# A change to a kernel

A Trainium2 kernel in raw Bass. Each change is traced through the code before it is run; then its result is given, and at the end why.

## The inputs

From the reference program:

~~~python
kernel_name = 'mk_adaln_attn_ffn_d1_seqx_r8_0e911f'
~~~

The reference program's inputs, by name, type and shape:

~~~text
x: float32 [32, 32, 128]
itok_B_0_15: int32 [32]
itok_B_0_2: int32 [32]
L0_cond_weights: float32 [16, 128, 128]
L0_cond_b: float32 [16, 128]
L0_attn_time_decay: float32 [128]
L0_attn_time_first: float32 [128]
L0_attn_time_mix_key: float32 [1, 1, 128]
L0_attn_time_mix_value: float32 [1, 1, 128]
L0_attn_time_mix_receptance: float32 [1, 1, 128]
L0_attn_w_key: float32 [128, 128]
L0_attn_w_value: float32 [128, 128]
L0_attn_w_receptance: float32 [128, 128]
L0_attn_w_output: float32 [128, 128]
L0_attn_rms_key: float32 [128]
L0_attn_rms_value: float32 [128]
L0_attn_rms_receptance: float32 [128]
L0_attn_rms_output: float32 [128]
L0_cond2_W1: float32 [128, 32]
L0_cond2_b1: float32 [32]
L0_cond2_v: float32 [32]
L0_ffn_shared_gate: float32 [128, 352]
L0_ffn_shared_up: float32 [128, 352]
L0_ffn_shared_down: float32 [352, 128]
L0_ffn_routed_gate: float32 [7, 128, 352]
L0_ffn_routed_up: float32 [7, 128, 352]
L0_ffn_routed_down: float32 [7, 352, 128]
L0_ffn_Wr: float32 [128, 7]
L0_ffn_routing_bias: float32 [7]
~~~

## The kernel

This version passes the check below. Parts that the changes do not touch are left out, as marked.

~~~python
from contextlib import ExitStack
import concourse.bass as bass
from concourse import mybir
ALU = mybir.AluOpType
ACT = mybir.ActivationFunctionType
AX_X = mybir.AxisListType.X
F32 = mybir.dt.float32
F32R = mybir.dt.float32r
BF16 = mybir.dt.bfloat16
I32 = mybir.dt.int32
P = 128
B, T, D = 32, 32, 128
SUBJECTS = 16
GATHER = {"vector": (0, 7), "scalar": (7, 13), "gpsimd": (13, 16)}
TILES = B * T // P
HALVES = 2
HB = B // HALVES
HT = TILES // HALVES
N = HB * T
TP = T + 1
HID = 352
CH = [(0, 128), (128, 128), (256, HID - 256)]
NCH = len(CH)
E_ROUTED = 7
E_ALL = E_ROUTED + 1
A_DIM = 32
GU = 2 * HID
PACK = GU + NCH * D
ROUND = 12582912.0
RMS_EPS = 1e-8
TINY = 1e-5
WIDE = 128
BIG = 1e30
COL = {n: i for i, n in enumerate(
    ["decay", "first", "mix_k", "mix_v", "mix_r", "rms_k", "rms_v", "rms_r", "rms_o"])}
def adaln_attention_ffn(nc, x, x_t, subject, prompt_type, cond, cols, attn_w, w1, b1_v,
                        router_w, router_b, experts, out):
    ctx = ExitStack()
    with ctx:
        def sb(name, shape, dt=F32):
            return ctx.enter_context(nc.sbuf_tensor(name, shape, dt))
        def sem(name):
            return ctx.enter_context(nc.semaphore(name))
        x_tok = sb("x_tok", [P, TILES, D])
        x_ch = sb("x_ch", [P, B, T])
        subj = sb("subj", [1, B], I32)
        ptype_i = sb("ptype_i", [P, TILES], I32)
        cond_w = sb("cond_w", [P, B, D + 1])
        vec = sb("vec", [P, len(COL)])
        aw = sb("aw", [P, 4, D])
        w1_sb = sb("w1_sb", [P, A_DIM])
        b1v = sb("b1v", [A_DIM, 2])
# ... lines 53 to 57 left out
        ident = sb("ident", [P, P])
        ones = sb("ones", [P, P])
        zeros = sb("zeros", [P, N], BF16)
        zero_col = sb("zero_col", [P, 1])
# ... lines 62 to 76 left out
        scan_w = sb("scan_w", [P, HB, TP])
        abs_sum = sb("abs_sum", [P, 4])
        w_mean = sb("w_mean", [P, 4])
        w_scale = sb("w_scale", [P, 4])
        w_back = sb("w_back", [P, 4])
        w_round = sb("w_round", [P, 4, D])
        w_clip = sb("w_clip", [P, 4, D])
        w_q = sb("w_q", [P, 4, D], BF16)
        h_pad = sb("h_pad", [P, HALVES, HB, TP])
        shifted = sb("shifted", [P, HALVES, 3, N])
# ... lines 87 to 114 left out
        blocks = sb("blocks", [P, HALVES, HT, P])
        y = x_ch[:].rearrange("p (h b) t -> p h (b t)", h=HALVES)
        y_hi = sb("y_hi", [P, HALVES, N], F32R)
        y_lo = sb("y_lo", [P, HALVES, N], F32R)
# ... lines 119 to 126 left out
        yw_lo = [sb(f"yw_lo{i}", [P, N], F32R) for i in range(2)]
        silu, hid = mixed[:, 0, 0:2, :], mixed[:, 1, 0:2, :]
        hid_hi = [sb(f"hid_hi{i}", [P, N], F32R) for i in range(NCH)]
        hid_lo = [sb(f"hid_lo{i}", [P, N], F32R) for i in range(NCH)]
        acc_sb = square[:, :, 0, :]
        final = weighted[:].rearrange("p h m n -> p (h m n)")[:, 0:TILES * D].rearrange(
            "p (n d) -> p n d", n=TILES)
        ps = [ctx.enter_context(nc.psum_tensor(f"ps{i}", [P, 512], F32)) for i in range(8)]
        gate_ps, up_ps, bc_ps, acc_ps = ps[0:2], ps[2:4], ps[4:6], ps[6:8]
        def tiles(ap):
            return ap.rearrange("p (n c) -> p n c", n=HT)
        def steps(ap):
            return ap.rearrange("p (b t) -> p b t", t=T)
        def lane(ap, n):
            return ap.broadcast_to([P, n])
        names = """in_subj in_xt in_vec in_aw in_small in_x in_type in_cond stored
            const_ready zeros_ready zero_ready ident_ready one_less_done decay_done log_w_ready scan_ready abs_ready
            tot_ready w_q_ready back_ready penalty_ready count_ready ptype_ready
            h_ps h_ready shift_ready mix_ready square_ready weighted_ready weighted_r weighted_t sumsq_ready
            meansq_ready rms_ready scale_ready scale_bc quant_ready proj_ready back_bc back_sb
            k_ready eps_ready val_ready newv_ready e2v_ready r_ready exp_r_ready dec_arg_ready new_arg_ready dec_ready new_ready
            old_arg_ready new_u_arg_ready e1_ready e2_ready tau_ready alpha_ready old_v_ready numerator_ready o_ready sq_o wo_ready wo_t sumsq_o meansq_o rms_o scale_o
            bc_o quant_o out_ps x2_ready x2_t_ps x2_t_ready w1_ps tanh_ready score_ps
            soft_arg exp_s blocks_ready pooled_ps y_ready y_hi_ready y_split logit_ps
            exp_l route_ready vec_step pool_step pool_in
            weight_split column_ready expert_used bc_ready yw_ready yw_hi_ready yw_split gu_ready silu_ready
            hid_ready hid_hi_ready hid_split acc_ready acc_out out_t out_ready""".split()
        s = {n: sem(n) for n in names}
        gathered = {k: sem("gathered_" + k) for k in GATHER}
        table = "a subject's number is a row of the table of subjects"
        def gather(name, engine, eng, copy, between=lambda: None):
            first, end = GATHER[name]
            eng.wait_ge(s["in_subj"], 16)
            who = [nc.values_load_multi_w_load_instructions(
                subj[0:1, half * HB + first:half * HB + end], engines=[engine], min_val=0,
                max_val=SUBJECTS - 1, skip_runtime_bounds_check_because=table)[1]
                for half in range(HALVES)]
            eng.wait_ge(s["in_cond"], 16)
            for half in range(HALVES):
                if half:
                    between()
                for k in range(end - first):
                    b = half * HB + first + k
                    copy(cond_w[:, b:b + 1, :], cond_all[:, bass.ds(who[half][k], 1), :]
                         ).then_inc(gathered[name], 1)
        expert_in = [sem(f"expert_in{b}") for b in range(2)]
        block = ctx.enter_context(nc.Block())
        @block.sync
        def _(sp):
            sp.dma_start(subj[:], subject).then_inc(s["in_subj"], 16)
            sp.dma_start(cond_all[:].rearrange("p s d -> p (s d)"), cond).then_inc(s["in_cond"], 16)
            sp.dma_start(aw[:].rearrange("p m d -> p (m d)"), attn_w).then_inc(s["in_aw"], 16)
            sp.dma_start(x_ch[:].rearrange("p b t -> p (b t)"), x_t).then_inc(s["in_xt"], 16)
            for g in range(4):
                sp.dma_start(ptype_i[32 * g:32 * g + 32, :],
                             prompt_type[g:g + 1, :].broadcast_to([32, TILES])
                             ).then_inc(s["in_type"], 16)
            sp.dma_start(x_tok[:], x.rearrange("b t d -> (b t) d").rearrange("(n p) d -> p n d", p=P)
                         ).then_inc(s["in_x"], 16)
            sp.dma_start(w1_sb[:], w1).then_inc(s["in_small"], 16)
            sp.dma_start(b1v[:], b1_v).then_inc(s["in_small"], 16)
            sp.dma_start(wr[:, 0:E_ROUTED], router_w).then_inc(s["in_small"], 16)
            sp.dma_start(rbias[:], router_b.broadcast_to([P, E_ROUTED])).then_inc(s["in_small"], 16)
            for k, (first, end) in GATHER.items():
                sp.wait_ge(gathered[k], HALVES * (end - first))
            for e in range(2):
                sp.dma_start(raw[:, e, :], experts[e]).then_inc(expert_in[e], 16)
            with sp.Fori(0, E_ALL // 2 - 1) as i:
                for b in range(2):
                    sp.wait_ge(s["weight_split"], i * 2 + (b + 1))
                    sp.dma_start(raw[:, b, :], experts[bass.ds(i * 2 + (b + 2), 1)].rearrange(
                        "e p n -> p (e n)")).then_inc(expert_in[b], 16)
            sp.wait_ge(s["out_ready"], 1)
            o_v = out.rearrange("b t d -> (b t) d").rearrange("(n p) d -> p n d", p=P)
            sp.dma_start(o_v[:, 0:HT, :], final[:, 0:HT, :]).then_inc(s["stored"], 16)
            sp.wait_ge(s["out_ready"], 2)
            sp.dma_start(o_v[:, HT:, :], final[:, HT:, :]).then_inc(s["stored"], 16)
            sp.wait_ge(s["stored"], 32)
        @block.gpsimd
        def _(pool):
            step = [0]
            def then(ins):
                step[0] += 1
                ins.then_inc(s["pool_step"], 1)
                pool.wait_ge(s["pool_step"], step[0])
# ... lines 212 to 214 left out
            pool.affine_select(out=ident[:], in_=ident[:], compare_op=ALU.not_equal, fill=1.0, base=0,
                               pattern=[[-1, P]], channel_multiplier=1).then_inc(s["ident_ready"], 1)
            pool.memset(ones[:], 1.0).then_inc(s["const_ready"], 1)
            pool.memset(zero_col[:], 0.0).then_inc(s["const_ready"], 1)
            pool.memset(wr[:, E_ROUTED:], 0.0).then_inc(s["const_ready"], 1)
            pool.memset(neg_half[:], -0.5).then_inc(s["const_ready"], 1)
            pool.memset(h_pad[:, :, :, 0:1], 0.0).then_inc(s["const_ready"], 1)
            pool.memset(k_pad[:, :, :, 0:1], 0.0).then_inc(s["const_ready"], 1)
            pool.memset(dec_pad[:, :, :, 0:1], 0.0).then_inc(s["const_ready"], 1)
            pool.memset(new_pad[:, :, :, 0:1], 0.0).then_inc(s["const_ready"], 1)
            pool.memset(newv_pad[:, :, :, 0:1], 0.0).then_inc(s["const_ready"], 1)
            pool.memset(blocks[:], 0.0).then_inc(s["const_ready"], 1)
            pool.wait_ge(s["const_ready"], 10)
            for g in range(4):
                then(pool.iota(diff[32 * g:32 * g + 32, :], pattern=[[1, T]], base=0,
                               channel_multiplier=-1, allow_small_or_imprecise_dtypes=True))
            then(pool.iota(rank[:], pattern=[[-1, E_ROUTED]], base=E_ROUTED, channel_multiplier=0,
                           allow_small_or_imprecise_dtypes=True))
            then(pool.tensor_scalar(below[:], diff[:], 0.0, None, ALU.is_le))
            then(pool.tensor_scalar(above[:], diff[:], 0.0, None, ALU.is_ge))
            then(pool.tensor_tensor(other[:], below[:], above[:], ALU.add))
            then(pool.tensor_scalar(other[:], other[:], -1.0, 2.0, ALU.mult, ALU.add))
            gather("gpsimd", mybir.EngineType.Pool, pool, pool.tensor_copy)
            pool.wait_ge(s["in_type"], 64)
            then(pool.tensor_copy(ptype[:], ptype_i[:]))
            then(pool.tensor_scalar(is_kind[:, 0, :], ptype[:], 0.0, None, ALU.is_equal))
            then(pool.tensor_scalar(is_kind[:, 1, :], ptype[:], 1.0, None, ALU.is_equal))
            then(pool.tensor_tensor(is_kind[:, 2, :], is_kind[:, 0, :], is_kind[:, 1, :], ALU.add))
            then(pool.tensor_scalar(is_kind[:, 2, :], is_kind[:, 2, :], -1.0, 1.0, ALU.mult, ALU.add))
            shape = [P, TILES, T]
            def term(dst, kind, rows):
                then(pool.tensor_tensor(dst[:], is_kind[:, kind, :].unsqueeze(2).broadcast_to(shape),
                                        rows[:].unsqueeze(1).broadcast_to(shape), ALU.mult))
# ... lines 248 to 252 left out
            pool.tensor_scalar(penalty[:], mask[:], BIG, -BIG, ALU.mult, ALU.add
                               ).then_inc(s["penalty_ready"], 1)
            for half in range(HALVES):
                pool.wait_ge(s["mix_ready"], 3 * half + 3)
# ... lines 257 to 259 left out
            for half in range(HALVES):
                pool.wait_ge(s["meansq_ready"], half + 1)
                pool.tensor_tensor(stat[:, half, 1, :], stat[:, half, 0, :], neg_half[:], ALU.pow
                                   ).then_inc(s["rms_ready"], 1)
            def minus(dst, a, b, done):
                pool.tensor_tensor(dst, a, b, ALU.subtract).then_inc(s[done], 1)
            def wkv_args(half):
                old, new = eps[:, half, :, 0:T], eps[:, half, :, 1:TP]
                pool.wait_ge(s["eps_ready"], half + 1)
                minus(steps(dec_arg[:, half, :]), old, new, "dec_arg_ready")
                minus(steps(new_arg[:, half, :]), k_pad[:, half, :, 1:TP], new, "new_arg_ready")
                pool.wait_ge(s["tau_ready"], half + 1)
                minus(steps(arg[:, half, 0, :]), old, steps(tau[:, half, :]), "old_arg_ready")
            def values(half):
                pool.wait_ge(s["new_ready"], half + 1)
                pool.wait_ge(s["val_ready"], half + 1)
                pool.tensor_tensor(newv_pad[:, half, :, 1:TP], new_pad[:, half, :, 1:TP],
                                   steps(val[:, half, :]), ALU.mult).then_inc(s["newv_ready"], 1)
                pool.wait_ge(s["e2_ready"], half + 1)
                pool.tensor_tensor(prod[:, half, 2, :], e12[:, half, 1, :], val[:, half, :], ALU.mult
                                   ).then_inc(s["e2v_ready"], 1)
            def numerator(half):
                pool.wait_ge(s["e1_ready"], half + 1)
                pool.wait_ge(s["alpha_ready"], half + 1)
                pool.tensor_tensor(steps(prod[:, half, 1, :]), steps(e12[:, half, 0, :]),
                                   alpha[:, half, :, 0:T], ALU.mult).then_inc(s["old_v_ready"], 1)
                pool.wait_ge(s["old_v_ready"], half + 1)
                pool.wait_ge(s["e2v_ready"], half + 1)
                pool.tensor_tensor(prod[:, half, 1, :], prod[:, half, 1, :], prod[:, half, 2, :],
                                   ALU.add).then_inc(s["numerator_ready"], 1)
# ... lines 290 to 299 left out
            def split(e, pair, b):
                w = raw[:, b, :]
                pool.wait_ge(expert_in[b], (pair + 1) * 16)
                pool.tensor_tensor(w_hi[b][:], w, zero_col[:].broadcast_to([P, PACK]), ALU.add).then_inc(s["pool_in"], 1)
                pool.wait_ge(s["pool_in"], e + 1)
                pool.tensor_tensor(w_lo[b][:], w, w_hi[b][:].bitcast(F32), ALU.subtract
                                   ).then_inc(s["weight_split"], 1)
# ... lines 307 to 313 left out
        def _(act):
            act.dma_start(vec[:], cols).then_inc(s["in_vec"], 16)
            act.wait_ge(s["in_vec"], 16)
            act.activation(decay[:], vec[:, 0:1], ACT.Exp).then_inc(s["decay_done"], 1)
            gather("scalar", mybir.EngineType.Activation, act,
                   lambda o, x: act.activation(o, x, ACT.Copy))
            def per_half(f):
                for half in range(HALVES):
                    f(half)
            def shift(half):
                act.wait_ge(s["h_ready"], half + 1)
                act.wait_ge(s["one_less_done"], 1)
                for m in range(3):
                    act.activation(steps(shifted[:, half, m, :]), h_pad[:, half, :, 0:T], ACT.Identity,
                                   scale=one_less[:, m:m + 1]).then_inc(s["shift_ready"], 1)
            def squares(half):
                for m in range(3):
                    act.wait_ge(s["mix_ready"], 3 * half + m + 1)
                    act.activation(square[:, half, m, :], mixed[:, half, m, :], ACT.Square
                                   ).then_inc(s["square_ready"], 1)
# ... lines 334 to 336 left out
            def backs(half):
                for m in range(3):
                    act.wait_ge(s["back_bc"], 3 * half + m + 1)
                    act.activation(back[:, half, m, :], ps[4 * half][:], ACT.Copy
                                   ).then_inc(s["back_sb"], 1)
            per_half(backs)
            def exps(half):
                act.wait_ge(s["dec_arg_ready"], half + 1)
# ... lines 345 to 356 left out
                act.activation(exp_r[:, half, :], rec[:, half, :], ACT.Exp, scale=-1.0
                               ).then_inc(s["exp_r_ready"], 1)
            per_half(exps)
            def weigh_o(half):
                act.wait_ge(s["o_ready"], half + 1)
                act.activation(square[:, half, 0, :], mixed_o[:, half, :], ACT.Square
                               ).then_inc(s["sq_o"], 1)
                act.activation(weighted[:, half, 0, :], mixed_o[:, half, :], ACT.Identity,
                               scale=vec[:, 8:9]).then_inc(s["wo_ready"], 1)
            per_half(weigh_o)
            def x2_copy(half):
                act.wait_ge(s["x2_t_ps"], half + 1)
                act.activation(x2_t[:, half, :], ps[4 * half + 1][:], ACT.Copy
                               ).then_inc(s["x2_t_ready"], 1)
            def score_tanh(half):
                act.wait_ge(s["w1_ps"], half + 1)
                act.wait_ge(s["in_small"], 64)
                act.activation(tanh_t[:, half, :], ps[4 * half + 2][0:A_DIM, :], ACT.Tanh,
                               bias=b1v[:, 0:1]).then_inc(s["tanh_ready"], 1)
            def softmax(half):
                act.wait_ge(s["soft_arg"], half + 1)
                act.activation(soft[:, half], scores[:, half], ACT.Exp).then_inc(s["exp_s"], 1)
# ... lines 379 to 384 left out
            def y_copy(half):
                act.wait_ge(s["pooled_ps"], half + 1)
                act.activation(y[:, half, :], ps[4 * half + 1][:], ACT.Copy).then_inc(s["y_ready"], 1)
                act.activation(y_hi[:, half, :], ps[4 * half + 1][:], ACT.Copy
                               ).then_inc(s["y_hi_ready"], 1)
            per_half(y_copy)
            act.activation(yw_hi[1][:], ps[5][:], ACT.Copy).then_inc(s["y_hi_ready"], 1)
            act.wait_ge(s["yw_ready"], 2)
            act.activation(gate_e[:, 1], gate_e[:, 0], ACT.Exp, scale=-1.0).then_inc(s["exp_l"], 1)
            def yw_high(n, b):
                act.wait_ge(s["yw_ready"], n + 1)
                act.activation(yw_hi[b][:], yw, ACT.Copy).then_inc(s["yw_hi_ready"], 1)
            def chunk(q, b, c):
                rows = CH[c][1]
                act.wait_ge(s["gu_ready"], q + 1)
                act.activation(silu[0:rows, b, :], gate_ps[b][0:rows, :], ACT.Silu
                               ).then_inc(s["silu_ready"], 1)
            def high(q, b, c):
                rows = CH[c][1]
                act.wait_ge(s["hid_ready"], q + 1)
                act.activation(hid_hi[c][0:rows, :], hid[0:rows, b, :], ACT.Copy
                               ).then_inc(s["hid_hi_ready"], 1)
# ... lines 407 to 410 left out
            def body(i, last):
                for u in range(4):
                    for c in range(NCH):
                        k = NCH * u + c
                        if not (last and u == 3):
                            chunk(i * (4 * NCH) + (k + 3), (k + 3) % 2, c)
                        if last and u == 3 and c == 0:
                            act.wait_ge(s["acc_ready"], 1)
                        if not (last and u == 3 and c > 0):
                            high(i * (4 * NCH) + (k + 2), k % 2, (c + 2) % NCH)
                        if c == 0 and not (last and u >= 2):
                            yw_high(i * 4 + (u + 2), u % 2)
            with act.Fori(0, E_ALL // 2 - 1) as i:
                body(i, False)
            body(E_ALL // 2 - 1, True)
            for half in range(HALVES):
                act.wait_ge(*((s["acc_ready"], 1) if half == 0 else (s["expert_used"], E_ALL)))
                act.activation(acc_sb[:, half, :], acc_ps[half][:], ACT.Copy).then_inc(s["acc_out"], 1)
        @block.vector
        def _(v):
            step = [0]
            def then(ins):
                step[0] += 1
                ins.then_inc(s["vec_step"], 1)
                v.wait_ge(s["vec_step"], step[0])
            def weight_sums():
                v.wait_ge(s["in_aw"], 16)
                v.tensor_reduce(abs_sum[:], aw[:], AX_X, ALU.add, apply_absolute_value=True
                                ).then_inc(s["abs_ready"], 1)
            def note(ins):
                step[0] += 1
                ins.then_inc(s["vec_step"], 1)
                return step[0]
            gather("vector", mybir.EngineType.DVE, v, v.tensor_copy, weight_sums)
            v.wait_ge(s["in_vec"], 16)
            v.tensor_scalar(one_less[:], vec[:, 2:5], -1.0, 1.0, ALU.mult, ALU.add
                            ).then_inc(s["one_less_done"], 1)
            v.wait_ge(s["decay_done"], 1)
            v.tensor_scalar(log_w[:], decay[:], -1.0, None, ALU.mult).then_inc(s["log_w_ready"], 1)
            v.wait_ge(s["log_w_ready"], 1)
            v.wait_ge(s["const_ready"], 10)
            then(v.tensor_scalar(scan_w[:, :, 1:TP], h_pad[:, 0, :, 0:1].broadcast_to([P, HB, T]),
                                 log_w[:, 0:1], None, ALU.add))
            v.memset(scan_w[:, :, 0:1], -BIG).then_inc(s["scan_ready"], 1)
            v.wait_ge(s["tot_ready"], 1)
            then(v.tensor_scalar(w_mean[:], ps[7][:, 0:4], 1.0 / (D * D), TINY, ALU.mult, ALU.max))
            then(v.reciprocal(w_scale[:], w_mean[:]))
            v.tensor_scalar(w_back[:], w_mean[:], 1.0 / 127.0, None, ALU.mult).then_inc(s["back_ready"], 1)
            for m in range(4):
                last = v.tensor_scalar(w_round[:, m, :], aw[:, m, :], w_scale[:, m:m + 1], ROUND,
                                       ALU.mult, ALU.add)
            then(last)
            then(v.tensor_scalar(w_clip[:], w_round[:], -ROUND, 1.0, ALU.add, ALU.min))
            v.tensor_scalar(w_q[:], w_clip[:], -1.0, None, ALU.max).then_inc(s["w_q_ready"], 1)
            def per_half(f):
                for half in range(HALVES):
                    f(half)
            def h_out(half):
                v.wait_ge(s["h_ps"], half + 1)
                v.tensor_tensor(h_pad[:, half, :, 1:TP], steps(ps[4 * half][:]),
                                cond_w[:, half * HB:(half + 1) * HB, D:D + 1].broadcast_to([P, HB, T]),
                                ALU.add).then_inc(s["h_ready"], 1)
            def mix(half):
                v.wait_ge(s["h_ready"], half + 1)
                for m in range(3):
                    v.wait_ge(s["shift_ready"], 3 * half + m + 1)
                    v.scalar_tensor_tensor(out=steps(mixed[:, half, m, :]), in0=h_pad[:, half, :, 1:TP],
                                           scalar=vec[:, 2 + m:3 + m], in1=steps(shifted[:, half, m, :]),
                                           op0=ALU.mult, op1=ALU.add).then_inc(s["mix_ready"], 1)
            def weigh(half):
                for m in range(2):
                    v.wait_ge(s["mix_ready"], 3 * half + m + 1)
                    v.tensor_scalar(weighted[:, half, m, :], mixed[:, half, m, :], vec[:, 5 + m:6 + m],
                                    None, ALU.mult).then_inc(s["weighted_ready"], 1)
            h_out(0)
            mix(0)
            h_out(1)
            weigh(0)
            mix(1)
            weigh(1)
            def mean_squares(half, n, sumsq, meansq_sem):
                v.wait_ge(sumsq[0], half + 1)
                v.tensor_scalar(stat[:, half, 0, 0:n], sumsq[1], 1.0 / D, RMS_EPS, ALU.mult, ALU.add
                                ).then_inc(meansq_sem, 1)
            def peaks(half, n, turned):
                for m in range(n // HT):
                    v.wait_ge(turned, n // HT * half + m + 1)
                    last = v.tensor_reduce(stat[:, half, 2, HT * m:HT * m + HT],
                                           tiles(ps[4 * half + 1 + m][:]), AX_X, ALU.max,
                                           apply_absolute_value=True)
                then(last)
            def scale_rows(half, n, rms_sem, back_w, done):
                st = stat[:, half]
                v.wait_ge(rms_sem, half + 1)
                then(v.tensor_tensor(st[:, 3, 0:n], st[:, 2, 0:n], st[:, 1, 0:n], ALU.mult))
                then(v.tensor_scalar(st[:, 4, 0:n], st[:, 3, 0:n], TINY, None, ALU.max))
                then(v.reciprocal(st[:, 5, 0:n], st[:, 4, 0:n]))
                v.scalar_tensor_tensor(out=st[:, 6, 0:n], in0=st[:, 1, 0:n], scalar=127.0,
                                       in1=st[:, 5, 0:n], op0=ALU.mult, op1=ALU.mult).then_inc(done, 1)
                v.tensor_tensor(st[:, 7, 0:n].rearrange("p (m n) -> p m n", n=HT),
                                st[:, 4, 0:n].rearrange("p (m n) -> p m n", n=HT), back_w,
                                ALU.mult).then_inc(done, 1)
            v.wait_ge(s["back_ready"], 1)
            for half in range(HALVES):
                mean_squares(half, 3 * HT, (s["sumsq_ready"], ps[4 * half][:, 0:3 * HT]),
                             s["meansq_ready"])
                peaks(half, 3 * HT, s["weighted_t"])
            for half in range(HALVES):
                scale_rows(half, 3 * HT, s["rms_ready"],
                           w_back[:, 0:3].unsqueeze(2).broadcast_to([P, 3, HT]), s["scale_ready"])
            def quantise(half):
                got = [0] * 3
                for m in range(4):
                    if m < 3:
                        v.wait_ge(s["scale_bc"], 3 * half + m + 1)
                        v.wait_ge(*((s["weighted_ready"], 2 * half + m + 1) if m < 2 else
                                    (s["weighted_r"], half + 1)))
                        got[m] = note(v.tensor_tensor(scaled[:, half, m, :], weighted[:, half, m, :],
                                                      ps[4 * half + 1 + m][:], ALU.mult))
                    if m:
                        v.wait_ge(s["vec_step"], got[m - 1])
                        v.tensor_scalar(quant[:, half, m - 1, :], scaled[:, half, m - 1, :], ROUND, -ROUND,
                                        ALU.add, ALU.add).then_inc(s["quant_ready"], 1)
            per_half(quantise)
            def wkv_args(half):
                v.wait_ge(s["proj_ready"], 3 * half + 1)
# ... lines 537 to 542 left out
                v.tensor_tensor_scan(eps[:, half].rearrange(flat), scan_w[:].rearrange(flat),
                                     k_pad[:, half].rearrange(flat), 0.0, ALU.add, ALU.max
                                     ).then_inc(s["eps_ready"], 1)
                v.wait_ge(s["eps_ready"], half + 1)
                old, k = eps[:, half, :, 0:T], k_pad[:, half, :, 1:TP]
                v.scalar_tensor_tensor(out=steps(tau[:, half, :]), in0=k, scalar=vec[:, 1:2], in1=old,
                                       op0=ALU.add, op1=ALU.max).then_inc(s["tau_ready"], 1)
                v.wait_ge(s["tau_ready"], half + 1)
                v.scalar_tensor_tensor(out=steps(arg[:, half, 1, :]), in0=k, scalar=vec[:, 1:2],
# ... lines 552 to 557 left out
                v.tensor_tensor(val[:, half, :], ps[4 * half + 2][:], back[:, half, 1, :], ALU.mult
                                ).then_inc(s["val_ready"], 1)
            per_half(wkv_args)
            def wkv_sums(half):
                flat = "p b t -> p (b t)"
# ... lines 563 to 583 left out
            def wkv_quotient(half, divisor):
                pr = prod[:, half]
                v.wait_ge(s["vec_step"], divisor)
                then(v.reciprocal(pr[:, 0, :], pr[:, 3, :]))
                v.wait_ge(s["numerator_ready"], half + 1)
                v.tensor_tensor(mixed_o[:, half, :], pr[:, 1, :], pr[:, 0, :], ALU.mult
                                ).then_inc(s["o_ready"], 1)
            def mean_squares_o(half):
                mean_squares(half, HT, (s["sumsq_o"], ps[4 * half][:, 0:HT]), s["meansq_o"])
            def scale_rows_o(half):
                scale_rows(half, HT, s["rms_o"], w_back[:, 3:4].unsqueeze(2).broadcast_to([P, 1, HT]),
                           s["scale_o"])
            def quantise_o(half):
                v.wait_ge(s["bc_o"], half + 1)
                then(v.tensor_tensor(scaled[:, half, 0, :], weighted[:, half, 0, :],
                                     ps[4 * half + 2][:], ALU.mult))
                v.tensor_scalar(quant[:, half, 0, :], scaled[:, half, 0, :], ROUND, -ROUND,
                                ALU.add, ALU.add).then_inc(s["quant_o"], 1)
            def residual(half):
                v.wait_ge(s["out_ps"], half + 1)
                v.wait_ge(s["in_x"], 16)
                for n in range(HT):
                    t = half * HT + n
                    last = v.scalar_tensor_tensor(out=x2[:, t, :], in0=ps[4 * half + 3][:, n * D:(n + 1) * D],
                                                  scalar=stat[:, half, 7, n:n + 1], in1=x_tok[:, t, :],
                                                  op0=ALU.mult, op1=ALU.add)
                last.then_inc(s["x2_ready"], 1)
# ... lines 611 to 621 left out
            quantise_o(1)
            v.wait_ge(s["penalty_ready"], 1)
            v.tensor_reduce(count[:], mask[:], AX_X, ALU.add).then_inc(s["count_ready"], 1)
            def soft_in(half):
                v.wait_ge(s["score_ps"], half + 1)
                for g in range(4):
                    r = slice(32 * g, 32 * g + 32)
                    last = v.tensor_tensor(scores[r, half], tiles(ps[4 * half][:])[r, :, 32 * g:32 * g + 32],
                                           penalty[r, half * HT:(half + 1) * HT, :], ALU.add)
                then(last)
                then(v.tensor_reduce(row[:, half, 0, :], scores[:, half], AX_X, ALU.max))
                v.tensor_tensor(scores[:, half], scores[:, half],
                                row[:, half, 0, :].unsqueeze(2).broadcast_to([P, HT, T]), ALU.subtract
                                ).then_inc(s["soft_arg"], 1)
            def soft_out(half):
                v.wait_ge(s["exp_s"], half + 1)
                v.wait_ge(s["count_ready"], 1)
                then(v.tensor_reduce(row[:, half, 1, :], soft[:, half], AX_X, ALU.add))
                then(v.tensor_tensor(row[:, half, 2, :], row[:, half, 1, :],
# ... lines 641 to 652 left out
            def y_low(half):
                v.wait_ge(s["y_hi_ready"], half + 1)
                v.tensor_tensor(y_lo[:, half, :], y[:, half, :], y_hi[:, half, :].bitcast(F32),
                                ALU.subtract).then_inc(s["y_split"], 1)
# ... lines 657 to 659 left out
            def over(k):
                return gt[:, k, :].unsqueeze(2).broadcast_to(wide)
# ... lines 662 to 669 left out
            v.wait_ge(s["exp_l"], 1)
            then(v.tensor_scalar(ge[:, 2], ge[:, 1], 1.0, None, ALU.add))
            then(v.reciprocal(ge[:, 3], ge[:, 2]))
            def largest(k, probs):
                then(v.tensor_reduce(gt[:, k, :], ge[:, probs], AX_X, ALU.max))
                then(v.tensor_tensor(ge[:, 4], ge[:, probs], over(k), ALU.is_equal))
                then(v.tensor_tensor(ge[:, 4], ge[:, 4], rk, ALU.mult))
                then(v.tensor_reduce(gt[:, 2 + k, :], ge[:, 4], AX_X, ALU.max))
                then(v.tensor_tensor(ge[:, 5 + 2 * k], rk, over(2 + k), ALU.is_equal))
            def route_weights():
                then(v.tensor_tensor(gt[:, 4, :], gt[:, 0, :], gt[:, 1, :], ALU.add))
                then(v.reciprocal(gt[:, 5, :], gt[:, 4, :]))
                v.tensor_tensor(gt[:, 6, :], gt[:, 0, :], gt[:, 5, :], ALU.mult)
                then(v.tensor_tensor(gt[:, 7, :], gt[:, 1, :], gt[:, 5, :], ALU.mult))
                v.tensor_tensor(ge[:, 5], ge[:, 5], over(6), ALU.mult)
                then(v.tensor_tensor(ge[:, 7], ge[:, 7], over(7), ALU.mult))
                v.tensor_tensor(route[:], ge[:, 5], ge[:, 7], ALU.add).then_inc(s["route_ready"], 1)
                v.wait_ge(s["route_ready"], 1)
            def yw_product(n, b):
                v.wait_ge(s["bc_ready"], n - 1)
                v.wait_ge(s["yw_split"], n - 1)
                v.tensor_tensor(yw, y[:, b, :], bc_ps[b][:], ALU.mult).then_inc(s["yw_ready"], 1)
            def yw_low(n, b):
                v.wait_ge(s["yw_hi_ready"], n - 1)
                v.tensor_tensor(yw_lo[b][:], yw, yw_hi[b][:].bitcast(F32), ALU.subtract
                                ).then_inc(s["yw_split"], 1)
            def product(q, b, c):
                rows = CH[c][1]
                v.wait_ge(s["silu_ready"], q + 1)
                if not isinstance(q, int) or q > 1:
                    v.wait_ge(s["hid_split"], q - 1)
                v.tensor_tensor(hid[0:rows, b, :], silu[0:rows, b, :], up_ps[b][0:rows, :], ALU.mult
                                ).then_inc(s["hid_ready"], 1)
            def low(q, b, c):
                rows = CH[c][1]
                v.wait_ge(s["hid_hi_ready"], q + 1)
                v.tensor_tensor(hid_lo[c][0:rows, :], hid[0:rows, b, :],
                                hid_hi[c][0:rows, :].bitcast(F32), ALU.subtract
                                ).then_inc(s["hid_split"], 1)
            def column(e, half):
                v.tensor_copy(route_col[:, half, :].unsqueeze(2),
                              route[:, half * HT:(half + 1) * HT, bass.ds(e - 1, 1)]
                              ).then_inc(s["column_ready"], 1)
# ... lines 713 to 737 left out
            with v.Fori(0, E_ALL // 2 - 1) as i:
                body(i, False)
            body(E_ALL // 2 - 1, True)
            for half in range(HALVES):
                v.wait_ge(s["out_t"], half + 1)
                v.tensor_tensor(final[:, half * HT:(half + 1) * HT, :], tiles(ps[half][:]),
                                x2[:, half * HT:(half + 1) * HT, :], ALU.add
                                ).then_inc(s["out_ready"], 1)
        @block.tensor
        def _(pe):
            def per_half(f):
                for half in range(HALVES):
                    f(half)
            def spread(bank, column):
                for n in range(HT):
                    last = pe.transpose(bank[:, n * P:(n + 1) * P], lane(column(n), P), ident[:])
                return last
            def keep_warm(bank, count):
                for _ in range(count):
                    pe.matmul(bank[:], zeros[:, 0:P], zeros[:], start=True, stop=True)
            pe.wait_ge(s["zeros_ready"], 1)
            keep_warm(ps[6], 18)
            pe.wait_ge(s["abs_ready"], 1)
            pe.wait_ge(s["const_ready"], 10)
            pe.matmul(ps[7][:, 0:4], ones[:], abs_sum[:], start=True, stop=True).then_inc(s["tot_ready"], 1)
            pe.wait_ge(s["in_xt"], 16)
            def cond_product(half):
                for k, (first, end) in GATHER.items():
                    pe.wait_ge(gathered[k], (half + 1) * (end - first))
                for j in reversed(range(HB)):
                    b, j0 = half * HB + j, max(0, j + 1 - WIDE // T)
                    last = pe.matmul(ps[4 * half][:, j0 * T:(j + 1) * T], cond_w[:, b, 0:D],
                                     x_ch[:, half * HB + j0:b + 1, :], start=True, stop=True)
                last.then_inc(s["h_ps"], 1)
            per_half(cond_product)
            pe.wait_ge(s["ident_ready"], 1)
            pe.wait_ge(s["back_ready"], 1)
            def sum_squares(bank, column, squares):
                for n in range(HT):
                    at = column + n
                    last = pe.matmul(bank[:, at:at + WIDE], squares[:, n * P:(n + 1) * P],
                                     ones[:, 0:WIDE], start=True, stop=True)
                return last
            def turn(half):
                for m in range(3):
                    pe.wait_ge(s["square_ready"], 3 * half + m + 1)
                    last = sum_squares(ps[4 * half], m * HT, square[:, half, m, :])
                    if m == 2:
                        last.then_inc(s["sumsq_ready"], 1)
                    pe.wait_ge(*((s["weighted_ready"], 2 * half + m + 1) if m < 2 else
                                 (s["weighted_r"], half + 1)))
                    for n in range(HT):
                        last = pe.transpose(ps[4 * half + 1 + m][:, n * P:(n + 1) * P],
                                            weighted[:, half, m, n * P:(n + 1) * P], ident[:])
                    last.then_inc(s["weighted_t"], 1)
            per_half(turn)
            def scale_out(half):
                pe.wait_ge(s["scale_ready"], 2 * half + 2)
                for m in range(3):
                    spread(ps[4 * half + 1 + m],
                           lambda n: stat[:, half, 6, m * HT + n:m * HT + n + 1]
                           ).then_inc(s["scale_bc"], 1)
            per_half(scale_out)
            def project(half):
                pe.wait_ge(s["w_q_ready"], 1)
                for m in range(3):
                    if m:
                        pe.wait_ge(s["back_sb"], 3 * half + m)
                    spread(ps[4 * half], lambda n: stat[:, half, 7, m * HT + n:m * HT + n + 1]
                           ).then_inc(s["back_bc"], 1)
                    pe.wait_ge(s["quant_ready"], 3 * half + m + 1)
                    pe.matmul(ps[4 * half + 1 + m][:], w_q[:, m, :], quant[:, half, m, :],
                              start=True, stop=True).then_inc(s["proj_ready"], 1)
            per_half(project)
            def turn_o(half):
                pe.wait_ge(s["sq_o"], half + 1)
                sum_squares(ps[4 * half], 0, square[:, half, 0, :]).then_inc(s["sumsq_o"], 1)
                pe.wait_ge(s["wo_ready"], half + 1)
                for n in range(HT):
                    last = pe.transpose(ps[4 * half + 1][:, n * P:(n + 1) * P],
                                        weighted[:, half, 0, n * P:(n + 1) * P], ident[:])
                last.then_inc(s["wo_t"], 1)
            def scale_out_o(half):
                pe.wait_ge(s["scale_o"], 2 * half + 2)
                spread(ps[4 * half + 2], lambda n: stat[:, half, 6, n:n + 1]).then_inc(s["bc_o"], 1)
            def project_o(half):
                pe.wait_ge(s["quant_o"], half + 1)
                for n in range(HT):
                    last = pe.matmul(ps[4 * half + 3][:, n * D:(n + 1) * D],
                                     quant[:, half, 0, n * P:(n + 1) * P], w_q[:, 3, :],
                                     start=True, stop=True)
                last.then_inc(s["out_ps"], 1)
            def x2_turn(half):
                pe.wait_ge(s["x2_ready"], half + 1)
                for n in range(HT):
                    last = pe.transpose(ps[4 * half + 1][:, n * P:(n + 1) * P], x2[:, half * HT + n, :],
                                        ident[:])
                last.then_inc(s["x2_t_ps"], 1)
            def score(half):
                pe.wait_ge(s["in_small"], 64)
                pe.wait_ge(s["x2_t_ready"], half + 1)
                pe.matmul(ps[4 * half + 2][0:A_DIM, :], w1_sb[:], x2_t[:, half, :], start=True, stop=True
                          ).then_inc(s["w1_ps"], 1)
            def score_rows(half):
                pe.wait_ge(s["tanh_ready"], half + 1)
                pe.matmul(ps[4 * half][:], b1v[:, 1:2].broadcast_to([A_DIM, P]), tanh_t[:, half, :],
                          start=True, stop=True).then_inc(s["score_ps"], 1)
            def pooled(half):
                pe.wait_ge(s["blocks_ready"], half + 1)
                for n in range(HT):
                    last = pe.matmul(ps[4 * half + 1][:, n * P:(n + 1) * P], x2[:, half * HT + n, :],
                                     blocks[:, half, n, :], start=True, stop=True)
                last.then_inc(s["pooled_ps"], 1)
            turn_o(0)
            scale_out_o(0)
            keep_warm(ps[7], 8)
            project_o(0)
            turn_o(1)
            x2_turn(0)
            score(0)
            scale_out_o(1)
            project_o(1)
            score_rows(0)
            x2_turn(1)
            score(1)
            score_rows(1)
            pooled(0)
            keep_warm(ps[6], 4)
            for half in range(HALVES):
                pe.matmul(acc_ps[half][:], zeros[:, 0:P], zeros[:], start=True, stop=False,
                          skip_group_check=True)
            pooled(1)
            def logits(half):
                pe.wait_ge(s["y_ready"], half + 1)
                if half == 0:
                    pe.wait_ge(s["soft_arg"], 2)
                for n in range(HT):
                    at = (half * HT + n) * E_ROUTED
                    last = pe.matmul(ps[4][:, at:at + WIDE], y[:, half, n * P:(n + 1) * P], wr[:],
                                     start=True, stop=True)
                last.then_inc(s["logit_ps"], 1)
            per_half(logits)
            def spread_route(n, half):
                pe.wait_ge(s["column_ready"], n - 1)
                spread(bc_ps[half], lambda t: route_col[:, half, t:t + 1]).then_inc(s["bc_ready"], 1)
            def three(bank, lhs, rhs, start, stop):
                for k, (a, b) in enumerate(((0, 0), (0, 1), (1, 0))):
                    last = pe.matmul(bank, lhs[a], rhs[b], start=start and k == 0, stop=stop and k == 2,
                                     skip_group_check=not start)
                return last
            def gate_up(buf, w, half, c, up_in):
                at, rows = CH[c]
                three(gate_ps[buf][0:rows, :], (w_hi[w][:, at:at + rows], w_lo[w][:, at:at + rows]),
                      (y_hi[:, half, :], y_lo[:, half, :]), True, True)
                at += HID
                three(up_ps[buf][0:rows, :], (w_hi[w][:, at:at + rows], w_lo[w][:, at:at + rows]),
                      up_in, True, True).then_inc(s["gu_ready"], 1)
            def down(w, half, c, stop):
                rows = CH[c][1]
                at = GU + c * D
                return three(acc_ps[half][:], (w_hi[w][0:rows, at:at + D], w_lo[w][0:rows, at:at + D]),
                             (hid_hi[c][0:rows, :], hid_lo[c][0:rows, :]), False, stop)
# ... lines 900 to 928 left out
            with pe.Fori(0, E_ALL // 2 - 1) as i:
                body(i, False)
            body(E_ALL // 2 - 1, True)
            def out_turn(half):
                pe.wait_ge(s["acc_out"], half + 1)
                for n in range(HT):
                    last = pe.transpose(ps[half][:, n * P:(n + 1) * P], acc_sb[:, half, n * P:(n + 1) * P],
                                        ident[:])
                last.then_inc(s["out_t"], 1)
            per_half(out_turn)
def kernel(**inputs):
    import numpy as np
# ... lines 941 to 944 left out
    def experts_of(kind):
        return np.concatenate([a["L0_ffn_shared_" + kind][None], a["L0_ffn_routed_" + kind]])
    down = experts_of("down")
    padded = np.zeros((E_ALL, NCH * P, D), down.dtype)
    padded[:, :HID] = down
    arrays = {
        "x": a["x"],
        "x_t": a["x"].reshape(B * T, D).T,
        "subject": a["itok_B_0_15"].reshape(1, B),
        "prompt_type": a["itok_B_0_2"].reshape(TILES, 4).T,
        "cond": np.concatenate([a["L0_cond_weights"], a["L0_cond_b"][:, :, None]], axis=2
                               ).transpose(1, 0, 2).reshape(D, SUBJECTS * (D + 1)),
        "cols": np.stack([a["L0_attn_" + n].reshape(D) for n in (
# ... lines 958 to 970 left out
    for name, value in arrays.items():
        value = np.ascontiguousarray(value)
        feed["in_" + name] = value
        args.append(nc.dram_tensor("in_" + name, value.shape, mybir.dt.from_np(value.dtype),
                                   kind="ExternalInput").ap())
    out = nc.dram_tensor("out_0", (B, T, D), F32, kind="ExternalOutput").ap()
# ... lines 977 to 979 left out
~~~

## The check

Each version is built for the chip and then run in the instruction-level simulator with its race detector on. The run must end, and the outputs must be finite and agree with the reference within bounds. A version can fail by a data race, a semaphore race, a deadlock, NaN or inf, wrong values, a read of memory that it has not written, or a refusal by the build. The simulator fills memory that was never written with NaN and refuses most reads of bytes that still belong to an earlier tile. The race detector takes semaphore waits and drains, with what follows from them, as order. Queue order serves between TensorE's matmuls and transposes, except in the row-tile case below; on another engine it does not order a compute instruction's write after an earlier compute instruction's read, whatever the distance. It also counts as data races, when nothing orders them, two engines on one PSUM bank and 32-partition quadrant, reads included; two matmuls from different row tiles of one tiling mode into one bank and quadrant; and two Pool instructions in which different Q7 cores both read or both write the same 16 partitions, the cores being counted from each operand's start partition. A wait on an engine's compute instruction covers its earlier compute instructions. Most reads of SBUF or PSUM bytes last written under another tensor's name are refused, padding included.

## Change 1, to the kernel above

~~~diff
--- before.py
+++ after.py
@@ -11,7 +11,7 @@
 P = 128
 B, T, D = 32, 32, 128
 SUBJECTS = 16
-GATHER = {"vector": (0, 7), "scalar": (7, 13), "gpsimd": (13, 16)}
+GATHER = {"vector": (0, 7), "scalar": (7, 14), "gpsimd": (14, 16)}
 TILES = B * T // P
 HALVES = 2
 HB = B // HALVES
@@ -139,9 +139,9 @@
             return ap.rearrange("p (b t) -> p b t", t=T)
         def lane(ap, n):
             return ap.broadcast_to([P, n])
-        names = """in_subj in_xt in_vec in_aw in_small in_x in_type in_cond stored
+        names = """in_subj in_vec in_aw in_small in_x in_type in_cond stored
             const_ready zeros_ready zero_ready ident_ready one_less_done decay_done log_w_ready scan_ready abs_ready
-            tot_ready w_q_ready back_ready penalty_ready count_ready ptype_ready
+            tot_ready w_mean_ready w_q_ready back_ready penalty_ready count_ready ptype_ready
             h_ps h_ready shift_ready mix_ready square_ready weighted_ready weighted_r weighted_t sumsq_ready
             meansq_ready rms_ready scale_ready scale_bc quant_ready proj_ready back_bc back_sb
             k_ready eps_ready val_ready newv_ready e2v_ready r_ready exp_r_ready dec_arg_ready new_arg_ready dec_ready new_ready
@@ -154,7 +154,7 @@
         s = {n: sem(n) for n in names}
         gathered = {k: sem("gathered_" + k) for k in GATHER}
         table = "a subject's number is a row of the table of subjects"
-        def gather(name, engine, eng, copy, between=lambda: None):
+        def gather(name, engine, eng, copy):
             first, end = GATHER[name]
             eng.wait_ge(s["in_subj"], 16)
             who = [nc.values_load_multi_w_load_instructions(
@@ -163,20 +163,21 @@
                 for half in range(HALVES)]
             eng.wait_ge(s["in_cond"], 16)
             for half in range(HALVES):
-                if half:
-                    between()
                 for k in range(end - first):
                     b = half * HB + first + k
                     copy(cond_w[:, b:b + 1, :], cond_all[:, bass.ds(who[half][k], 1), :]
                          ).then_inc(gathered[name], 1)
+        in_xt = [sem(f"in_xt{h}") for h in range(HALVES)]
         expert_in = [sem(f"expert_in{b}") for b in range(2)]
         block = ctx.enter_context(nc.Block())
         @block.sync
         def _(sp):
             sp.dma_start(subj[:], subject).then_inc(s["in_subj"], 16)
             sp.dma_start(cond_all[:].rearrange("p s d -> p (s d)"), cond).then_inc(s["in_cond"], 16)
+            x_half = x_ch[:].rearrange("p (h b) t -> p h (b t)", h=HALVES)
+            sp.dma_start(x_half[:, 0, :], x_t[:, 0:N]).then_inc(in_xt[0], 16)
             sp.dma_start(aw[:].rearrange("p m d -> p (m d)"), attn_w).then_inc(s["in_aw"], 16)
-            sp.dma_start(x_ch[:].rearrange("p b t -> p (b t)"), x_t).then_inc(s["in_xt"], 16)
+            sp.dma_start(x_half[:, 1, :], x_t[:, N:]).then_inc(in_xt[1], 16)
             for g in range(4):
                 sp.dma_start(ptype_i[32 * g:32 * g + 32, :],
                              prompt_type[g:g + 1, :].broadcast_to([32, TILES])
@@ -441,7 +442,8 @@
                 step[0] += 1
                 ins.then_inc(s["vec_step"], 1)
                 return step[0]
-            gather("vector", mybir.EngineType.DVE, v, v.tensor_copy, weight_sums)
+            gather("vector", mybir.EngineType.DVE, v, v.tensor_copy)
+            weight_sums()
             v.wait_ge(s["in_vec"], 16)
             v.tensor_scalar(one_less[:], vec[:, 2:5], -1.0, 1.0, ALU.mult, ALU.add
                             ).then_inc(s["one_less_done"], 1)
@@ -452,16 +454,6 @@
             then(v.tensor_scalar(scan_w[:, :, 1:TP], h_pad[:, 0, :, 0:1].broadcast_to([P, HB, T]),
                                  log_w[:, 0:1], None, ALU.add))
             v.memset(scan_w[:, :, 0:1], -BIG).then_inc(s["scan_ready"], 1)
-            v.wait_ge(s["tot_ready"], 1)
-            then(v.tensor_scalar(w_mean[:], ps[7][:, 0:4], 1.0 / (D * D), TINY, ALU.mult, ALU.max))
-            then(v.reciprocal(w_scale[:], w_mean[:]))
-            v.tensor_scalar(w_back[:], w_mean[:], 1.0 / 127.0, None, ALU.mult).then_inc(s["back_ready"], 1)
-            for m in range(4):
-                last = v.tensor_scalar(w_round[:, m, :], aw[:, m, :], w_scale[:, m:m + 1], ROUND,
-                                       ALU.mult, ALU.add)
-            then(last)
-            then(v.tensor_scalar(w_clip[:], w_round[:], -ROUND, 1.0, ALU.add, ALU.min))
-            v.tensor_scalar(w_q[:], w_clip[:], -1.0, None, ALU.max).then_inc(s["w_q_ready"], 1)
             def per_half(f):
                 for half in range(HALVES):
                     f(half)
@@ -484,6 +476,9 @@
                                     None, ALU.mult).then_inc(s["weighted_ready"], 1)
             h_out(0)
             mix(0)
+            v.wait_ge(s["tot_ready"], 1)
+            v.tensor_scalar(w_mean[:], ps[7][:, 0:4], 1.0 / (D * D), TINY, ALU.mult, ALU.max
+                            ).then_inc(s["w_mean_ready"], 1)
             h_out(1)
             weigh(0)
             mix(1)
@@ -510,11 +505,23 @@
                 v.tensor_tensor(st[:, 7, 0:n].rearrange("p (m n) -> p m n", n=HT),
                                 st[:, 4, 0:n].rearrange("p (m n) -> p m n", n=HT), back_w,
                                 ALU.mult).then_inc(done, 1)
-            v.wait_ge(s["back_ready"], 1)
+            def quantise_weights():
+                v.wait_ge(s["w_mean_ready"], 1)
+                then(v.reciprocal(w_scale[:], w_mean[:]))
+                v.tensor_scalar(w_back[:], w_mean[:], 1.0 / 127.0, None, ALU.mult).then_inc(s["back_ready"], 1)
+                for m in range(4):
+                    last = v.tensor_scalar(w_round[:, m, :], aw[:, m, :], w_scale[:, m:m + 1], ROUND,
+                                           ALU.mult, ALU.add)
+                then(last)
+                then(v.tensor_scalar(w_clip[:], w_round[:], -ROUND, 1.0, ALU.add, ALU.min))
+                v.tensor_scalar(w_q[:], w_clip[:], -1.0, None, ALU.max).then_inc(s["w_q_ready"], 1)
             for half in range(HALVES):
                 mean_squares(half, 3 * HT, (s["sumsq_ready"], ps[4 * half][:, 0:3 * HT]),
                              s["meansq_ready"])
                 peaks(half, 3 * HT, s["weighted_t"])
+                if half == 0:
+                    quantise_weights()
+            v.wait_ge(s["back_ready"], 1)
             for half in range(HALVES):
                 scale_rows(half, 3 * HT, s["rms_ready"],
                            w_back[:, 0:3].unsqueeze(2).broadcast_to([P, 3, HT]), s["scale_ready"])
@@ -756,12 +763,9 @@
                 for _ in range(count):
                     pe.matmul(bank[:], zeros[:, 0:P], zeros[:], start=True, stop=True)
             pe.wait_ge(s["zeros_ready"], 1)
-            keep_warm(ps[6], 18)
-            pe.wait_ge(s["abs_ready"], 1)
-            pe.wait_ge(s["const_ready"], 10)
-            pe.matmul(ps[7][:, 0:4], ones[:], abs_sum[:], start=True, stop=True).then_inc(s["tot_ready"], 1)
-            pe.wait_ge(s["in_xt"], 16)
+            keep_warm(ps[6], 15)
             def cond_product(half):
+                pe.wait_ge(in_xt[half], 16)
                 for k, (first, end) in GATHER.items():
                     pe.wait_ge(gathered[k], (half + 1) * (end - first))
                 for j in reversed(range(HB)):
@@ -769,9 +773,12 @@
                     last = pe.matmul(ps[4 * half][:, j0 * T:(j + 1) * T], cond_w[:, b, 0:D],
                                      x_ch[:, half * HB + j0:b + 1, :], start=True, stop=True)
                 last.then_inc(s["h_ps"], 1)
-            per_half(cond_product)
+            cond_product(0)
+            pe.wait_ge(s["abs_ready"], 1)
+            pe.wait_ge(s["const_ready"], 10)
+            pe.matmul(ps[7][:, 0:4], ones[:], abs_sum[:], start=True, stop=True).then_inc(s["tot_ready"], 1)
+            cond_product(1)
             pe.wait_ge(s["ident_ready"], 1)
-            pe.wait_ge(s["back_ready"], 1)
             def sum_squares(bank, column, squares):
                 for n in range(HT):
                     at = column + n
@@ -790,7 +797,11 @@
                         last = pe.transpose(ps[4 * half + 1 + m][:, n * P:(n + 1) * P],
                                             weighted[:, half, m, n * P:(n + 1) * P], ident[:])
                     last.then_inc(s["weighted_t"], 1)
-            per_half(turn)
+            turn(0)
+            pe.wait_ge(s["w_mean_ready"], 1)
+            turn(1)
+            pe.wait_ge(s["meansq_ready"], 1)
+            keep_warm(ps[0], 8)
             def scale_out(half):
                 pe.wait_ge(s["scale_ready"], 2 * half + 2)
                 for m in range(3):
@@ -856,10 +867,14 @@
             x2_turn(0)
             score(0)
             scale_out_o(1)
+            keep_warm(ps[7], 5)
             project_o(1)
             score_rows(0)
+            keep_warm(ps[6], 2)
             x2_turn(1)
+            keep_warm(ps[6], 3)
             score(1)
+            keep_warm(ps[4], 4)
             score_rows(1)
             pooled(0)
             keep_warm(ps[6], 4)
~~~

### Trace

1. Hunks in order.
- `GATHER`: scalar takes columns 7 to 13, gpsimd 14 and 15. Touches `cond_w`, `gathered`, and the load registers of both engines.
- `names`: drops `in_xt`, adds `w_mean_ready`. A list `in_xt` of two semaphores is added.
- `gather` loses `between`; `weight_sums()` runs after the vector gather.
- The `x_t` DMA is split into two halves around the `aw` DMA.
- Vector: the weight statistics leave the start. `w_mean` (reads `ps[7]`) goes after `mix(0)`; the rest becomes `quantise_weights`, after `peaks` of half 0. The wait on `back_ready` moves behind that loop.
- PE: 15 warm matmuls instead of 18; the `ps[7]` total moves between the two `cond_product` calls; the wait on `back_ready` becomes `w_mean_ready` before `turn(1)`; `keep_warm(ps[0], 8)` follows `turn(1)`.
- PE tail: new `keep_warm` on `ps[7]`, `ps[6]` twice, `ps[4]`.

2. Gather split. For scalar, `end - first` = 7, so half 0 covers b = 7..13 and half 1 covers 23..29; for gpsimd the count is 2, covering 14, 15 and 30, 31; vector keeps 0..6 and 16..22. All 32 columns are written once. PE waits 7, 7, 2 for half 0 and 14, 14, 4 for half 1; sync waits 14, 14, 4. All counts are computed from `GATHER`, so they agree. The seven-value load has the same width that the vector engine already performs.

3. `x_t` split. `x_half` has shape [128, 2, 512]; `x_t` is [128, 1024], so `x_t[:, 0:N]` and `x_t[:, N:]` are each [128, 512]. `cond_product(0)` reads `x_ch` columns j0..b, at most 15, after `pe.wait_ge(in_xt[half], 16)`; half 1 reads 16..31 after `in_xt[1]`. Could the second DMA's early increments satisfy the first wait? The Trainium skill warns that two DMAs in flight on one semaphore allow exactly that; here each has its own semaphore. Later `y_copy` overwrites `x_ch` behind `pooled_ps`, which PE increments after both waits, so the DMA writes and the PE reads precede it.

4. Moved vector code at the start. After the gathers: `abs_ready`, `one_less`, `decay_done`, `log_w`, `scan_w`, then `h_out(0)` waiting for `h_ps` = 1. Does PE need something from the vector engine that comes after that? `cond_product(0)` needs `zeros_ready`, `in_xt[0]` and the gathers only. Then PE waits for `abs_ready`, incremented before `h_out(0)`, and `const_ready` 10, which Pool finishes before its own gather. No cycle exists here. `abs_sum` is read by PE behind `abs_ready`; `ones` behind `const_ready`.

5. `mix(0)` needs `shift_ready` 3, from Activation, which needs `h_ready` 1 and `one_less_done`. Then the vector engine waits for `tot_ready`, already issued by PE independently of `h_out(0)`, and writes `w_mean`. `h_out(1)` waits for `h_ps` 2, from `cond_product(1)`, which waits on no vector result other than its gathers and `abs_ready`. Activation's calling order is in left-out lines 334 to 336; the vector order `h_out(0)`, `mix(0)`, `h_out(1)`, `weigh(0)` that it serves is kept.

6. PSUM bank `ps[7]`. PE writes columns 0..3 before `tot_ready`; the vector read increments `w_mean_ready` itself. In between PE writes `ps[4]` (`cond_product(1)`) and `ps[0..3]` (`turn(0)`). The next PE write to `ps[7]` is the m = 2 transposes of `turn(1)`, behind `pe.wait_ge(s["w_mean_ready"], 1)`. That replaces what the removed `back_ready` wait protected. Could PE stall there? The vector engine computes `w_mean` before `h_out(1)` and `weigh(0)`, so it has passed already when `turn(0)` can end.

7. `quantise_weights`. It waits for `w_mean_ready`, then `then` covers `w_scale` before the four `w_round` instructions; `then(last)` covers them before `w_clip`, whose own `then` covers it before `w_q`. `w_back` increments `back_ready`, and the vector engine waits on that before the first `scale_rows`, its first reader. `project` still waits for `w_q_ready`. `aw` was covered by `in_aw` in `weight_sums`. The `vec_step` number is counted at each emission, so moving the calls renumbers it consistently: each `then` waits for its own number and later `note` values follow.

8. Does the vector position create a cycle? The loop for half 0 needs `sumsq_ready` 1 and `weighted_t` 1, 2, 3, all from `turn(0)`; `quantise_weights` needs nothing more from PE. Half 1 needs `turn(1)`, which precedes the new `meansq_ready` wait on PE. That wait needs value 1, incremented by `mean_squares` of half 0. Closed.

9. `keep_warm(ps[0], 8)`. Who still reads `ps[0]`? `h_out(0)` finished before `h_ready` 1, hence before the squares. `mean_squares` reads `ps[0][:, 0:12]`, and the increment of `meansq_ready` is on that very instruction. PE waits for 1 first. Meanwhile `peaks(0)` reads `ps[1..3]` and half 1 reads `ps[4..7]`, other banks. `backs(0)` reads `ps[0]` only after `back_bc`, which the later `spread` in `project(0)` increments.

10. Tail, `keep_warm(ps[7], 5)` between `scale_out_o(1)` and `project_o(1)`. An older `keep_warm(ps[7], 8)` already wrote the bank; no PE increment announces `ps[7]` to a reader between the two. The residual read of half 1 waits for `out_ps` 2, incremented by `project_o(1)` afterwards.

11. `keep_warm(ps[6], 2)` and `(ps[6], 3)`. `ps[6]` carried the half 1 scales, read by `quantise_o(1)` under `then`; only afterwards is `quant_o` incremented to 2, and `project_o(1)` has waited for 2 before these matmuls. The next useful data is `score(1)`, behind both, so `score_tanh(1)` sees the score and not zeros. The older `keep_warm(ps[6], 4)` comes after `score_rows(1)`, which waits for `tanh_ready` 2, the end of that read.

12. `keep_warm(ps[4], 4)` after `score(1)`. The last reader of `ps[4]` is `mean_squares_o(1)`; `scale_out_o(1)` waited for `scale_o` 4, which follows `rms_o` 2 and so, along the `_o` chain, `meansq_o` 2. `score_rows(1)` then overwrites all 512 columns, with `start=True`. That matmul has K = 32 while the warm ones have K = 128: is this a row-tile conflict? The check names different row tiles of one tiling mode; a full-height matmul and a 32-row one both start at row 0 and differ in mode, so queue order serves. `soft_in(1)` reads after `score_ps` 2.

13. Legality. `zeros` is the same bf16 operand as in existing warm matmuls, behind `zeros_ready`. `w_mean` reads one PSUM tensor on VectorE and writes SBUF, which is allowed. The semaphore count grows by two; the list is below the 256 on the core, of which some are reserved.

14. Weighing. Left out in part are `wkv_args`, `exps` and `body`; the printed lines never need them for the changed orderings. The riskiest new access is the write of `turn(1)` over `ps[7]`, closed by `pe.wait_ge(s["w_mean_ready"], 1)`; next is `keep_warm(ps[0], 8)`, closed by `pe.wait_ge(s["meansq_ready"], 1)`. No fault stands, so a pass is forecast, with residual risk in the mixed-K writes to `ps[4]`.

Verdict before the run: it passes the check (chance of passing: 92 in 100).

### Result

The version passed the check.

## Why change 1 passed

A near version failed with a data race:

~~~text
PsumBankConflict: PSUM bank conflict (core 0): DVE READ(ps7) and the earlier PE WRITE(ps7) both use PSUM bank 7, partitions 0-31, and nothing orders them: the earlier instruction is PE instruction #96 and engine DVE is only synchronized with PE instructions through #72.
Prior Instruction I-1472 :  PE Matmult out=[dt.float32@ps7_set+384:[[512, 128], [1, 128]]] in=[dt.float32@ident_set:[[128, 128], [1, 128]], dt.float32@weighted_set+2944:[[3072, 128], [1, 128]]] start_tensor_calc=True stop_tensor_calc=True is_transpose=True tile_size=(128, 128) tile_position=(0, 0)  update:S[weighted_t]++1
[cut]
~~~

From that version to this one:

~~~diff
--- before.py
+++ after.py
@@ -12,5 +12,5 @@
 B, T, D = 32, 32, 128
 SUBJECTS = 16
-GATHER = {"vector": (0, 7), "scalar": (7, 13), "gpsimd": (13, 16)}
+GATHER = {"vector": (0, 7), "scalar": (7, 14), "gpsimd": (14, 16)}
 TILES = B * T // P
 HALVES = 2
@@ -142,5 +142,5 @@
         names = """in_subj in_vec in_aw in_small in_x in_type in_cond stored
             const_ready zeros_ready zero_ready ident_ready one_less_done decay_done log_w_ready scan_ready abs_ready
-            tot_ready w_q_ready back_ready penalty_ready count_ready ptype_ready
+            tot_ready w_mean_ready w_q_ready back_ready penalty_ready count_ready ptype_ready
             h_ps h_ready shift_ready mix_ready square_ready weighted_ready weighted_r weighted_t sumsq_ready
             meansq_ready rms_ready scale_ready scale_bc quant_ready proj_ready back_bc back_sb
@@ -477,4 +477,7 @@
             h_out(0)
             mix(0)
+            v.wait_ge(s["tot_ready"], 1)
+            v.tensor_scalar(w_mean[:], ps[7][:, 0:4], 1.0 / (D * D), TINY, ALU.mult, ALU.max
+                            ).then_inc(s["w_mean_ready"], 1)
             h_out(1)
             weigh(0)
@@ -504,6 +507,5 @@
                                 ALU.mult).then_inc(done, 1)
             def quantise_weights():
-                v.wait_ge(s["tot_ready"], 1)
-                then(v.tensor_scalar(w_mean[:], ps[7][:, 0:4], 1.0 / (D * D), TINY, ALU.mult, ALU.max))
+                v.wait_ge(s["w_mean_ready"], 1)
                 then(v.reciprocal(w_scale[:], w_mean[:]))
                 v.tensor_scalar(w_back[:], w_mean[:], 1.0 / 127.0, None, ALU.mult).then_inc(s["back_ready"], 1)
@@ -796,5 +798,7 @@
                                             weighted[:, half, m, n * P:(n + 1) * P], ident[:])
                     last.then_inc(s["weighted_t"], 1)
-            per_half(turn)
+            turn(0)
+            pe.wait_ge(s["w_mean_ready"], 1)
+            turn(1)
             pe.wait_ge(s["meansq_ready"], 1)
             keep_warm(ps[0], 8)
~~~

The tightest spot is `ps[7]`. PE writes the weight total into `ps[7][:, 0:4]`, and `turn(1)` later writes its m = 2 transposes into all of that bank. The vector read must fall between the two.

Here the read stands right after `mix(0)` and increments `w_mean_ready` itself, and PE runs `pe.wait_ge(s["w_mean_ready"], 1)` before `turn(1)`. The read is therefore finished before any transpose of half 1 is issued.

The near version read `ps[7]` inside `quantise_weights`, after `peaks` of half 0, so behind `tot_ready` and the end of `turn(0)`, and PE ran `per_half(turn)` with no wait on that read before `turn(1)`. Its message names that pair: a PE transpose into `ps7` at `+384` with `weighted_t`, and a DVE read of `ps7`, with DVE synchronised only through PE instruction #72 while the write is #96. The offset 384 is the last of the four m = 2 transposes of `turn(1)`.

The rule is in the check and in the Trainium skill's page on PSUM: two engines on one bank and quadrant must be ordered. In the kernel before the change, `pe.wait_ge(s["back_ready"], 1)` ahead of `per_half(turn)` gave that order. The `GATHER` hunk does not bear on it.

The trace in hindsight. The forecast was right. Step 6 decided it: it found the replaced `back_ready` wait and the next PE write to `ps[7]`, and step 14 ranked that access first.

Step 13 is right in "The semaphore count grows by two": `in_xt` leaves the names, `w_mean_ready` enters, and two `in_xt` semaphores are added, so the net is 1 - 1 + 2 = 2. 

Step 5 rested partly on left-out lines 334 to 336 for Activation's order. The pass settles, for the simulator, the doubt over mixed-K writes to `ps[4]` in step 12; the chip was not run.

To carry over. When a PSUM read is moved later and the PE wait that followed it is removed, find the next PE write to that bank and, where no drain or barrier stands between, check that PE waits on a semaphore incremented by the read itself, by a later compute instruction of the reading engine, or by something that has waited for one of these.
